# A change to a kernel

A Trainium2 kernel in raw Bass. Each change is traced through the code before it is run; then its result is given, and at the end why.

## The inputs

From the reference program:

~~~python
kernel_name = 'mk_conv_attn_hybrid_d4_conv_nchw512_r4_16571d'
~~~

The reference program's inputs, by name, type and shape:

~~~text
x: float32 [16, 128, 16, 16]
L0_conv_memory: float32 [256, 128]
L1_conv_w1: float32 [384, 128]
L1_conv_b1: float32 [384]
L1_conv_wa: float32 [128, 128]
L1_conv_ba: float32 [128]
L1_conv_wb: float32 [384, 128]
L1_conv_bb: float32 [384]
L1_conv_w2: float32 [128, 128]
L1_conv_b2: float32 [128]
L2_attn_wq: float32 [128, 128]
L2_attn_wk: float32 [128, 128]
L2_attn_wv: float32 [128, 128]
L2_attn_wo: float32 [128, 16]
L2_ffn_gate_w: float32 [16, 128]
L2_ffn_wg: float32 [16, 512, 128]
L2_ffn_wu: float32 [16, 512, 128]
L2_ffn_wd: float32 [16, 128, 512]
L2_ffn_swg: float32 [256, 128]
L2_ffn_swu: float32 [256, 128]
L2_ffn_swd: float32 [128, 256]
L3_attn_w_qkv: float32 [384, 128]
L3_attn_w_out: float32 [128, 128]
L3_ffn_W_router: float32 [128, 8]
L3_ffn_W1: float32 [8, 128, 512]
L3_ffn_b1: float32 [8, 512]
L3_ffn_W2: float32 [8, 512, 128]
L3_ffn_b2: float32 [8, 128]
~~~

## The kernel

This version passes the check below. Parts that the changes do not touch are left out, as marked.

~~~python
from contextlib import ExitStack
import concourse.bass as bass
from concourse import mybir
import numpy as np
F32 = mybir.dt.float32
BF16 = mybir.dt.bfloat16
I32 = mybir.dt.int32
U32 = mybir.dt.uint32
ALU = mybir.AluOpType
ACT = mybir.ActivationFunctionType
AX = mybir.AxisListType
P = 128
C = 128
B, HH, WW = 16, 16, 16
T = HH * WW
NT = B * T // P
MEM = 256
NH, HD = 8, 16
BH = B * NH
class Space:
    def __init__(self, nc, ctx, spent):
        self.nc, self.ctx, self.spent = nc, ctx, spent
        self.sems = []
        ctx.callback(self.give_back)
    def sb(self, name, shape, dt=F32):
        return self.ctx.enter_context(self.nc.sbuf_tensor(name, shape, dt))
    def ps(self, name, shape, dt=F32):
        return self.ctx.enter_context(self.nc.psum_tensor(name, shape, dt))
    def sem(self, name):
        self.sems.append(self.nc.alloc_semaphore(name))
        return self.sems[-1]
    def give_back(self):
        self.spent += self.sems
# ... lines 34 to 77 left out
        def _(sp):
            sp.dma_start(mem_rows[:], memory.rearrange("(m p) c -> p m c", p=P)).then_inc(mem_in, 16)
            for i in range(4):
                sp.dma_start(keep.xc[:, 4 * i:4 * i + 4, :],
                             x[4 * i:4 * i + 4].rearrange("b c h w -> c b (h w)")).then_inc(x_in[i], 16)
        @block.gpsimd
        def _(pool):
            pool.memset(keep.ident[:], 0.0).then_inc(const_ready, 1)
            pool.memset(keep.group4[:], 0.25).then_inc(const_ready, 1)
            pool.memset(keep.ones[:], 1.0).then_inc(const_ready, 1)
            pool.wait_ge(const_ready, 3)
            pool.affine_select(out=keep.ident[:], in_=keep.ident[:], compare_op=ALU.not_equal, fill=1.0,
                               base=0, pattern=[[-1, P]], channel_multiplier=1).then_inc(const_ready, 1)
            v = keep.group4[:].rearrange("p (g k) -> p g k", k=4)
            pool.affine_select(out=v, in_=v, compare_op=ALU.is_ge, fill=0.0,
                               base=0, pattern=[[-4, 32], [0, 4]], channel_multiplier=1).then_inc(const_ready, 1)
            pool.wait_ge(const_ready, 5)
            pool.affine_select(out=v, in_=v, compare_op=ALU.is_ge, fill=0.0,
                               base=3, pattern=[[4, 32], [0, 4]], channel_multiplier=-1).then_inc(const_ready, 1)
        @block.scalar
        def _(act):
            act.wait_ge(mem_len, 2)
            act.activation(mem_norm[:, 2:4], mem_norm[:, 0:2], ACT.Sqrt).then_inc(mem_len, 1)
            norm_scalar(act, g)
        @block.vector
        def _(dve):
            dve.wait_ge(mem_in, 16)
            for m in range(2):
                dve.tensor_tensor_reduce(mem_sq[:, m, :], mem_rows[:, m, :], mem_rows[:, m, :], 1.0, 0.0,
                                         ALU.mult, ALU.add, mem_norm[:, m:m + 1]).then_inc(mem_len, 1)
            dve.wait_ge(mem_len, 3)
            dve.tensor_scalar(mem_norm[:, 0:2], mem_norm[:, 2:4], 1e-12, None, ALU.max).then_inc(mem_len, 1)
            dve.wait_ge(mem_len, 4)
            dve.reciprocal(mem_norm[:, 2:4], mem_norm[:, 0:2]).then_inc(mem_len, 1)
            dve.wait_ge(mem_len, 5)
            for m in range(2):
                dve.tensor_scalar(mem_rows[:, m, :], mem_rows[:, m, :], mem_norm[:, 2 + m:3 + m], None,
                                  ALU.mult).then_inc(mem_step, 1)
            for i in range(4):
                dve.wait_ge(x_in[i], 16)
                with dve.Fori(4 * i, 4 * i + 4) as b:
                    dve.bn_stats(keep.bn[:, b, :], keep.xc[:, b, :]).then_inc(bn_done, 1)
            dve.wait_ge(mem_turned, 1)
            dve.tensor_copy(keep.mem_t[:], ps_mem[:, 0:MEM]).then_inc(mem_step, 1)
            dve.wait_ge(bn_done, B)
            norm_vector(dve, g, keep)
        @block.tensor
        def _(pe):
            pe.wait_ge(const_ready, 6)
            pe.wait_ge(mem_step, 2)
            for m in range(2):
                last = pe.transpose(ps_mem[:, m * P:(m + 1) * P], mem_rows[:, m, :], keep.ident[:])
            last.then_inc(mem_turned, 1)
            norm_tensor(pe, g, keep)
class norm_space:
    def __init__(self, nc, s, name):
        self.mv = s.sb(name + "_mv", [P, B, 2])
        self.both = s.sb(name + "_both", [P, 2, B])
        self.sq = s.sb(name + "_sq", [P, B])
        self.group = s.sb(name + "_group", [P, 2, B])
        self.gvar = s.sb(name + "_gvar", [P, B])
        self.gstd = s.sb(name + "_gstd", [P, B])
        self.ps = s.ps(name + "_ps", [P, 512])
        self.aggregated = s.sem(name + "_aggregated")
        self.channel = s.sem(name + "_channel")
        self.summed = s.sem(name + "_summed")
        self.step = s.sem(name + "_step")
        self.rstd = s.sem(name + "_rstd")
# ... lines 146 to 205 left out
        def _(act):
            def norm(b, u, early):
                if not early:
                    act.wait_ge(similar, b - 1)
                act.activation(xn[:, u].rearrange("p a b -> p (a b)"), keep.xc[:, b, :], ACT.Identity,
                               bias=keep.shift[:, bass.ds(b, 1)], scale=keep.rstd[:, bass.ds(b, 1)]).then_inc(normed, 1)
            def square(b, u, early):
                act.wait_ge(normed, b + 1)
                if not early:
                    act.wait_ge(similar, b - 1)
                act.activation(sq[:, u], xn[:, u], ACT.Square).then_inc(squared, 1)
            def length_out(b, u, early):
                act.wait_ge(similar, b + 1)
                if not early:
                    act.wait_ge(least_ready, b - 1)
                act.activation(length[:, u, :], ps_len[u][:, 0:2], ACT.Sqrt).then_inc(len_ready, 1)
            lagged(act, B, 2, [(3, length_out), (1, square), (0, norm)])
            norm_scalar(act, g)
        @block.tensor
        def _(pe):
            def compare(b, u, early):
                pe.wait_ge(squared, b + 1)
                if not early:
                    pe.wait_ge(indexed, 2 * (b - 1))
                    pe.wait_ge(len_ready, b - 1)
                for h in range(2):
                    pe.matmul(ps_sim[u][:, h, :], xn[:, u, h, :], keep.mem_t[:], start=True, stop=True)
                for h in range(2):
                    last = pe.matmul(ps_len[u][:, h:h + 1], sq[:, u, h, :], keep.ones[:, 0:1], start=True, stop=True)
                last.then_inc(similar, 1)
            def turn(b, u, early):
                pe.wait_ge(masked, 2 * b + 2)
                if not early:
                    pe.wait_ge(added, b - 1)
                for h in range(2):
                    last = pe.transpose(ps_row[u][:, h * P:(h + 1) * P], rowm[:, u, h, :], keep.ident[:])
                last.then_inc(turned, 1)
            lagged(pe, B, 2, [(7, turn), (2, compare)])
            norm_tensor(pe, g, keep)
        @block.gpsimd
        def _(pool):
            def gather(b, u, early):
                pool.wait_ge(indexed, 2 * b + 2)
                if not early:
                    pool.wait_ge(masked, 2 * (b - 1))
                pool.sem_inc(keep.waited)
                for h in range(2):
                    pool.indirect_dma_start(row[:, u, h, :], None, memory,
                                            bass.IndirectOffsetOnAxis(where[:, u, h, 0:1], 0)).then_inc(gathered[2 * u + h], 16)
            pool.memset(zero[:], 0.0).then_inc(zeroed, 1)
            lagged(pool, B, 2, [(4, gather)])
        @block.sync
        def _(sp):
            rows = xs_dram.rearrange("(a p b) c -> a p (b c)", p=P, b=8)
            sp.wait_ge(zeroed, 1)
            for i in range(rows.shape[0]):
                sp.dma_start(rows[i], zero[:]).then_inc(slots_stored, 16)
            sp.wait_ge(slots_stored, 16 * rows.shape[0])
# ... lines 264 to 310 left out
    def __init__(self, keep):
        self.bn, self.rstd, self.shift = keep.bn, keep.rstd2, keep.shift2
SHIFTS = [(0, 1), (2, 1), (1, 0), (1, 2), (1, 1)]
DOWN, UP, RIGHT, LEFT, STAY = range(5)
BRANCH_SHIFT = [[DOWN, UP, RIGHT, LEFT], [RIGHT, LEFT, DOWN, UP], [STAY] * 4]
GATE_OF_SHIFT = [0, 0, 1, 1, 2]
Q = 32
# ... lines 318 to 360 left out
        def _(sp):
            for dst, src in ((w1t[:], w1_t), (wat[:], wa_t), (wbt[:], wb_t), (keep.w2t[:], w2_t),
                             (b1s[:], b1), (bas[:], ba),
                             (bbs[:], bb), (b2s[:], b2)):
                sp.dma_start(dst, src).then_inc(w_in, 16)
            sp.wait_ge(zeroed, 1)
            for k in range(2):
                for q in range(4):
                    sp.dma_start(keep.w1s[Q * q:Q * q + Q, BRANCH_SHIFT[k][q], :],
                                 w1_rows[k * C + Q * q:k * C + Q * q + Q, :]).then_inc(rows_in, 16)
            sp.dma_start(keep.w1s[:, STAY, :], w1_rows[2 * C:3 * C, :]).then_inc(rows_in, 16)
            sp.wait_ge(rows_in, 16 * 9)
        @block.gpsimd
        def _(pool):
            pool.memset(keep.w1s[:], 0.0).then_inc(zeroed, 1)
        @block.scalar
        def _(act):
            with act.Fori(0, B) as b:
                act.activation(pad[:, b, 1:17, 1:17], keep.xc[:, b, :].rearrange("p (h w) -> p h w", w=WW),
                               ACT.Identity, bias=keep.shift2[:, bass.ds(b, 1)],
                               scale=keep.rstd2[:, bass.ds(b, 1)]).then_inc(padded, 1)
            act.wait_ge(hid_ps, 1)
            act.activation(hidden[:], ps_hid[:, 0:B], ACT.Gelu, bias=bas[:, 0:1]).then_inc(hid_sb, 1)
            act.wait_ge(soft, 6)
            act.activation(gate[:], hat[:], ACT.Exp).then_inc(exped, 1)
# ... lines 386 to 437 left out
        def _(pe):
            pe.wait_ge(w_in, 16 * 8)
            pe.wait_ge(summed, 11)
            for q in range(4):
                for k in range(3):
                    last = pe.matmul(ps_pool[Q * q:Q * q + Q, 0:B], w1t[:, k * C + Q * q:k * C + Q * q + Q],
                                     sums[:, BRANCH_SHIFT[k][q], :], start=(k == 0), stop=(k == 2))
            last.then_inc(pool_ps, 1)
            pe.wait_ge(pool_sb, 3)
            pe.matmul(ps_hid[:, 0:B], wat[:], pooled[:], start=True, stop=True).then_inc(hid_ps, 1)
            pe.wait_ge(hid_sb, 1)
            for k in range(3):
                last = pe.matmul(ps_hat[:, k * B:(k + 1) * B], wbt[:, k * C:(k + 1) * C], hidden[:], start=True, stop=True)
            last.then_inc(hat_ps, 1)
            pe.wait_ge(soft, 18)
            pe.matmul(ps_bias[:, 0:B], keep.w2t[:], mixed[:], start=True, stop=True).then_inc(bias_ps, 1)
def shifted_convolution(nc, top, keep):
    with ExitStack() as ctx:
# ... lines 456 to 467 left out
        turned = s.sem("cv_turned")
        stored = s.sem("cv_stored")
        counted = s.sem("cv_counted")
        block = ctx.enter_context(nc.Block())
        @block.vector
        def _(dve):
            def gate(b, u, early):
                if not early:
                    dve.wait_ge(joined, b - 1)
                for k in range(3):
                    dve.tensor_scalar(w2g[:, u, k, :], keep.w2t[:], keep.gate[:, k, bass.ds(b, 1)], None,
                                      ALU.mult).then_inc(gated, 1)
            def add(b, u, early):
                dve.wait_ge(shifted, b + 1)
                if not early:
                    dve.wait_ge(turned, b - 1)
                dve.scalar_tensor_tensor(xnew[:, u].rearrange("p a b -> p (a b)"), ps_z[u][:, 0:T],
                                         keep.zbias[:, bass.ds(b, 1)], keep.xc[:, b, :], ALU.add, ALU.add).then_inc(added, 1)
            def count(b, u, early):
                dve.wait_ge(stored, b + 1)
                for h in range(2):
                    dve.bn_stats(keep.tbn[:, 2 * b + h, :], keep.t[:, 2 * b + h, :]).then_inc(counted, 1)
            lagged(dve, B, 2, [(7, count), (4, add), (0, gate)])
        @block.scalar
        def _(act):
            def copy(b, u, early):
                act.wait_ge(joined, b + 1)
                if not early:
                    act.wait_ge(shifted, b - 1)
                act.activation(both[:, u, 0:4, :], ps_both[u][:, 0, :].rearrange("p (a b) -> p a b", b=C), ACT.Copy).then_inc(copied, 1)
                act.activation(both[:, u, 4, :], ps_both[u][:, 1, 0:C], ACT.Copy).then_inc(copied, 1)
            def store(b, u, early):
                act.wait_ge(turned, b + 1)
                act.activation(keep.t[:, bass.ds(2 * b, 2), :], ps_t[u][:, 0:T].rearrange("p (a b) -> p a b", b=C),
                               ACT.Copy).then_inc(stored, 1)
            lagged(act, B, 2, [(6, store), (2, copy)])
        @block.tensor
        def _(pe):
# ... lines 506 to 521 left out
            def turn(b, u, early):
                pe.wait_ge(added, b + 1)
                if not early:
                    pe.wait_ge(stored, b - 1)
                for h in range(2):
                    last = pe.transpose(ps_t[u][:, h * P:(h + 1) * P], xnew[:, u, h, :], keep.ident[:])
                last.then_inc(turned, 1)
            lagged(pe, B, 2, [(5, turn), (3, shift), (1, join)])
class TokenNorm:
    def __init__(self, s, keep, name, first=0, end=NT, eps=1e-5):
        self.keep, self.first, self.end, self.eps = keep, first, end, eps
        self.mv = s.sb(name + "_mv", [P, end - first, 2])
        self.var = s.sb(name + "_var", [P, end - first])
        self.aggregated = s.sem(name + "_aggregated")
        self.varied = s.sem(name + "_varied")
        self.rooted = s.sem(name + "_rooted")
        self.inverted = s.sem(name + "_inverted")
        self.ready = s.sem(name + "_ready")
# ... lines 540 to 553 left out
def soft_projections(nc, top, wqkv, wo, q_dram, keep):
    NG = 3 * NH
# ... lines 556 to 594 left out
        def _(sp):
            sp.dma_start(w[:], wqkv).then_inc(w_in, 16)
            sp.dma_start(wos[:], wo).then_inc(w_in, 16)
            for i in range(4):
                sp.wait_ge(unpacked, 3 * NT // 4 * (i + 1))
                part = slice(i * B * T // 4, (i + 1) * B * T // 4)
                sp.dma_start(q_dram[:, part], q_t[:, part]).then_inc(q_out, 16)
            sp.wait_ge(q_out, 64)
# ... lines 603 to 684 left out
            def turn(j, u, early):
                pe.wait_ge(normed, j + 1)
                if not early:
                    pe.wait_ge(xt_ready, j - 1)
                pe.transpose(ps_x[u][:, 0:P], xn[:, u, :], keep.ident[:]).then_inc(turned, 1)
# ... lines 690 to 709 left out
QUARTER = 64
GROUP = 4
NGROUP = T // GROUP
PER_Q = QUARTER // GROUP
ZR = 3
QX = 3
PAIRS = B // 2
def rosa_attention(nc, top, q_dram, keep):
    with ExitStack() as ctx:
# ... lines 719 to 768 left out
        U = len(units)
# ... lines 770 to 772 left out
        def by_dve(n):
            return units[n][0] is None or units[n][0] < PER_Q
# ... lines 775 to 780 left out
        def units_at(g):
            return [n for n in range(U) if units[n][0] == g]
        def items_before(q):
            return sum(units[n][0] is None or units[n][0] < PER_Q * q for n, _ in items)
# ... lines 785 to 900 left out
                act.wait_ge(bias_ready, g + 1)
                for i in range(GROUP):
                    n = GROUP * g + i + 1
                    act.activation(z[:, g % ZR, i, 0:n], z[:, g % ZR, i, 0:n], ACT.Exp, bias=bias[:, g % 2, i:i + 1],
                                   scale=10.0).then_inc(exped, 1)
            for n in range(B):
                hold(n, 0)
            act.wait_ge(cleared, 3)
            for g in range(NGROUP):
                if g >= 2:
                    back(g - 2)
                for n in units_at(g):
                    for k in units[n][3]:
                        hold(n, k)
                exp(g)
            back(NGROUP - 2)
            back(NGROUP - 1)
        @block.vector
        def _(dve):
            def scan(r):
                g, i = divmod(r, GROUP)
                nk = chunks[g // PER_Q]
                if i == 0:
                    dve.wait_ge(row_turned, g + 1)
                if r == 0:
                    dve.wait_ge(cleared, 3)
                else:
                    dve.wait_ge(scanned, r)
                if r >= 2:
                    dve.wait_ge(peaked, r - 1)
                at = i * nk * P
                dve.scalar_tensor_tensor(y[:, r % 2, 1:r + 2], y[:, (r + 1) % 2, 0:r + 1], 1.0,
                                         ps_row[g % 2][:, at // 512, at % 512:at % 512 + r + 1],
                                         ALU.add, ALU.mult).then_inc(scanned, 1)
            def add_prior(r):
                g, i = divmod(r, GROUP)
                if i == 0 and g >= ZR:
                    dve.wait_ge(back_turned, back_no[g - ZR, chunks[(g - ZR) // PER_Q] - 1] + 1)
                if i == 0 and g >= 2:
                    dve.wait_ge(exped, GROUP * (g - 1))
                dve.wait_ge(prior_ready, r + 1)
                dve.wait_ge(scanned, r + 1)
                dve.tensor_tensor_reduce(z[:, g % ZR, i, 0:r + 1], y[:, r % 2, 1:r + 2], prior[:, r % 4, 0:r + 1],
                                         1.0, -3.0e38, ALU.add, ALU.max, peak[:, g % 2, i:i + 1]).then_inc(peaked, 1)
            def back(g):
                q = g // PER_Q
                for k in range(chunks[q]):
                    no = back_no[g, k]
                    if no % 2 == 1:
                        dve.wait_ge(back_turned, no + 1)
                        r = GROUP * g % QUARTER
                        dve.tensor_copy(held[place[q][k]][:, r:r + GROUP, :].rearrange("p a b -> p (a b)"),
                                        ps_back[1][:]).then_inc(back_dve, 1)
            def scale(q, m):
                n = PAIRS * q + m
                rows = slice(QUARTER * (q % 2), QUARTER * (q % 2) + QUARTER)
                sums = sum_buffer(q, m)[rows, 0:2 * NH * (HD + 1)].rearrange("p (i h d) -> p i h d", i=2, d=HD + 1)
                dve.wait_ge(summed, n + 1)
                dve.reciprocal(inv[rows, n % 2], sums[:, :, :, HD]).then_inc(inverted, 1)
                dve.wait_ge(inverted, n + 1)
                if n >= 2:
                    dve.wait_ge(added, n - 1)
                dve.tensor_tensor(o[rows, n % 2], sums[:, :, :, 0:HD],
                                  inv[rows, n % 2, :, :, None].to_broadcast([QUARTER, 2, NH, HD]), ALU.mult).then_inc(scaled, 1)
            def count(q, m):
                if q % 2 == 0:
                    return
                dve.wait_ge(added, PAIRS * q + m + 1)
                for b in (2 * m, 2 * m + 1):
                    j = 2 * b + q // 2
                    dve.bn_stats(keep.tbn[:, j, :], keep.t[:, j, :]).then_inc(counted, 1)
            for n in range(B):
                spread(dve, n, qx_dve)
            for n in units_at(0):
                spread(dve, n, qx_dve)
            for g in range(NGROUP):
                for i in range(GROUP):
                    scan(GROUP * g + i)
                    if g or i:
                        add_prior(GROUP * g + i - 1)
                    if i == 0 and g:
                        dve.wait_ge(peaked, GROUP * g)
                        dve.tensor_scalar(bias[:, (g - 1) % 2, :], peak[:, (g - 1) % 2, :], -10.0, None, ALU.mult).then_inc(bias_ready, 1)
                    if i == 1:
                        for q, m in (sums_at(g - 1) if g else []):
                            scale(q, m)
                if g >= 2:
                    back(g - 2)
                for q, m in (sums_at(g - 3) if g >= 3 else []):
                    count(q, m)
                for n in units_at(g + 1):
                    if by_dve(n):
                        spread(dve, n, qx_dve)
            add_prior(T - 1)
            dve.wait_ge(peaked, T)
            dve.tensor_scalar(bias[:, (NGROUP - 1) % 2, :], peak[:, (NGROUP - 1) % 2, :], -10.0, None, ALU.mult).then_inc(bias_ready, 1)
            back(NGROUP - 2)
            back(NGROUP - 1)
            for q, m in last_sums:
                scale(q, m)
                if m:
                    count(q, m - 1)
            count(3, PAIRS - 1)
        @block.sync
        def _(sp):
            for n in range(U):
                _, q, b, _ = units[n]
                if n >= 4:
                    wait_spread(sp, n - 4)
                at = T * b + QUARTER * q
                sp.dma_start(q_in[:, n % 4, :], q_dram[:, at:at + QUARTER]).then_inc(q_loaded[n % 4], 16)
        @block.gpsimd
        def _(pool):
            def position(r):
                if r >= 4:
                    pool.wait_ge(peaked, r - 3)
                pool.tensor_scalar(prior[:, r % 4, 0:r + 1], iota[:, 0:r + 1], 1.0 / (r + 1), None, ALU.mult).then_inc(prior_ready, 1)
            def add(q, m):
                n = PAIRS * q + m
                rows = slice(QUARTER * (q % 2), QUARTER * (q % 2) + QUARTER)
                pool.wait_ge(prior_ready, priors)
                pool.wait_ge(qx_pool, expanded)
                pool.wait_ge(scaled, n + 1)
                j = 4 * m + q // 2
                at = keep.t[rows, j:j + 3:2, :].rearrange("p i (h d) -> p i h d", d=HD)
                pool.tensor_tensor(at, at, o[rows, n % 2], ALU.add).then_inc(added, 1)
            pool.memset(z[:].rearrange("p a b c -> p (a b c)"), 0.0).then_inc(cleared, 1)
            pool.memset(y[:].rearrange("p a b -> p (a b)"), 0.0).then_inc(cleared, 1)
            pool.iota(iota_i, pattern=[[1, T]], base=0, channel_multiplier=0).then_inc(iota_ready, 1)
            pool.wait_ge(iota_ready, 1)
            pool.tensor_copy(iota[:], iota_i).then_inc(iota_ready, 1)
            pool.wait_ge(iota_ready, 2)
            pool.memset(bias[:].rearrange("p a b -> p (a b)"), 0.0).then_inc(cleared, 1)
            for r in range(GROUP):
                position(r)
            for g in range(NGROUP):
                if g + 1 < NGROUP:
                    for i in range(GROUP):
                        position(GROUP * (g + 1) + i)
                for n in units_at(g + 1):
                    if not by_dve(n):
                        spread(pool, n, qx_pool)
                priors = min(GROUP * (g + 2), T)
                expanded = sum(not by_dve(n) and units[n][0] <= g + 1 for n in range(U))
                for q, m in (sums_at(g - 1) if g else []):
                    add(q, m)
                    pool.wait_ge(added, PAIRS * q + m + 1)
            for q, m in last_sums:
                add(q, m)
                pool.wait_ge(added, PAIRS * q + m + 1)
TOPK = 2
LOT = 4
HID = 512
KC = HID // P
SLOTS = 80 * P
XR = 4
class Moe:
    def __init__(self, s, name, experts, swiglu):
        self.name, self.n, self.swiglu = name, experts, swiglu
        self.tiles = (B * T * TOPK // P + experts) // 2 * 2
        self.up = [s.sb(f"{name}_up{i}", [P, experts, HID]) for i in range(2 if swiglu else 1)]
        self.down = s.sb(f"{name}_down", [P, experts, KC, C])
        if not swiglu:
            self.b1 = s.sb(f"{name}_b1", [P, experts, KC])
            self.b2 = s.sb(f"{name}_b2", [P, experts, C])
        self.slot = s.sb(f"{name}_slot", [P, NT, TOPK], U32)
        self.weight = s.sb(f"{name}_weight", [P, TOPK, NT])
        self.of_tile = s.sb(f"{name}_of_tile", [P, self.tiles], I32)
        self.up_in = [s.sem(f"{name}_up_in{i}") for i in range(2)]
        self.down_in = s.sem(f"{name}_down_in")
def load_experts(sp, m, up, down, b1=None, b2=None):
    half = m.n // 2
    for lot in range(2):
        part = slice(lot * half, (lot + 1) * half)
        for dst, src in zip(m.up, up):
            sp.dma_start(dst[:, part], src[:, part]).then_inc(m.up_in[lot], 16)
        sp.dma_start(m.down[:, part], down[:, part]).then_inc(m.down_in, 16)
    if b1 is not None:
        sp.dma_start(m.b1[:], b1).then_inc(m.down_in, 16)
        sp.dma_start(m.b2[:], b2[None, :, :].to_broadcast([P, m.n, C])).then_inc(m.down_in, 16)
def route(nc, top, m, router, loads, xn, keep):
    E, N = m.n, NT * m.n
    name = m.name
    with ExitStack() as ctx:
        s = Space(nc, ctx, keep.spent)
        def sb(what, shape, dt=F32):
            return s.sb(f"{name}_{what}", shape, dt)
        def sem(what):
            return s.sem(f"{name}_{what}")
        w = sb("router", [P, E])
        xt = sb("xt", [P, 2, LOT, P])
        lg = sb("lg", [P, NT, E])
        low = sb("low", [P, NT, E])
        pick = [sb(f"pick{k}", [P, NT, E]) for k in range(TOPK)]
        both = sb("both", [P, NT, E])
        tmp = sb("tmp", [P, NT, E])
        run = [sb(f"run{i}", [P, E, NT]) for i in range(2)]
        own = sb("own", [P, E, NT])
        at = sb("at", [P, NT])
        inv = sb("inv", [P, NT])
        idx = sb("idx", [P, NT])
        slot_f = sb("slot_f", [P, NT, TOPK])
        order_i = sb("order_i", [P, E], I32)
        order = sb("order", [P, E])
        number_i = sb("number_i", [P, m.tiles], I32)
        number = sb("number", [P, m.tiles])
        before = sb("before", [P, P])
        count = sb("count", [P, E])
        whole_i = sb("whole_i", [P, E], I32)
        whole = sb("whole", [P, E])
        end = [sb(f"end{i}", [P, E]) for i in range(2)]
        first = sb("first", [P, E])
        passed = sb("passed", [P, m.tiles, E])
        of_f = sb("of_f", [P, m.tiles])
        norm_of = TokenNorm(s, keep, name + "_norm")
        ps_x = [s.ps(f"{name}_ps_x{i}", [P, 512]) for i in range(2)]
        ps_l = [s.ps(f"{name}_ps_l{i}", [P, 512]) for i in range(2)]
        ps_in = s.ps(f"{name}_ps_in", [P, 512])
        ps_all = s.ps(f"{name}_ps_all", [P, 512])
        w_in, const = sem("w_in"), sem("const")
        normed, turned, xt_ready, logits, lg_ready = (sem(x) for x in ("normed", "turned", "xt_ready", "logits", "lg_ready"))
        step, exped, ranked = sem("step"), sem("exped"), sem("ranked")
        block = ctx.enter_context(nc.Block())
        @block.sync
        def _(sp):
            sp.dma_start(w[:], router).then_inc(w_in, 16)
            loads(sp)
        @block.gpsimd
        def _(pool):
            pool.memset(before[:], 1.0).then_inc(const, 1)
            pool.iota(order_i[:], pattern=[[1, E]], base=-64, channel_multiplier=0).then_inc(const, 1)
            pool.iota(number_i[:], pattern=[[1, m.tiles]], base=0, channel_multiplier=0).then_inc(const, 1)
            pool.wait_ge(const, 3)
            pool.affine_select(out=before[:], in_=before[:], compare_op=ALU.is_gt, fill=0.0, base=0,
                               pattern=[[1, P]], channel_multiplier=-1).then_inc(const, 1)
            pool.tensor_copy(order[:], order_i[:]).then_inc(const, 1)
            pool.tensor_copy(number[:], number_i[:]).then_inc(const, 1)
        @block.scalar
        def _(act):
            def norm(j, u, early):
                act.activation(xn[:, j, :], keep.t[:, j, :], ACT.Identity, bias=keep.tshift[:, bass.ds(j, 1)],
                               scale=keep.tscale[:, bass.ds(j, 1)]).then_inc(normed, 1)
            norm_of.root(act)
            act.wait_ge(norm_of.ready, 1)
            in_turn(act, NT, 2, norm)
            act.wait_ge(step, 2)
            act.activation(lg[:], lg[:], ACT.Exp).then_inc(exped, 1)
        @block.tensor
        def _(pe):
            def turn(n):
                pe.wait_ge(normed, LOT * (n + 1))
                if n >= 2:
                    pe.wait_ge(xt_ready, n - 1)
                for i in range(LOT):
                    last = pe.transpose(ps_x[n % 2][:, i * P:(i + 1) * P], xn[:, LOT * n + i, :], keep.ident[:])
                last.then_inc(turned, 1)
            def project(n):
                pe.wait_ge(xt_ready, n + 1)
                if n >= 2:
                    pe.wait_ge(lg_ready, n - 1)
                for i in range(LOT):
                    last = pe.matmul(ps_l[n % 2][:, i * E:(i + 1) * E], xt[:, n % 2, i, :], w[:], start=True, stop=True)
                last.then_inc(logits, 1)
            pe.wait_ge(w_in, 16)
            for n in range(NT // LOT):
                turn(n)
                if n:
                    project(n - 1)
            project(NT // LOT - 1)
            pe.wait_ge(ranked, 1)
            pe.wait_ge(const, 6)
            pe.matmul(ps_in[:, 0:N], before[:], both[:].rearrange("p a b -> p (a b)"), start=True, stop=True).then_inc(ranked, 1)
            pe.matmul(ps_all[:, 0:N], keep.ones[:], both[:].rearrange("p a b -> p (a b)"), start=True, stop=True).then_inc(ranked, 1)
        @block.vector
        def _(dve):
            def x_out(n, u, early):
                dve.wait_ge(turned, n + 1)
                if not early:
                    dve.wait_ge(logits, n - 1)
                dve.tensor_copy(xt[:, u].rearrange("p a b -> p (a b)"), ps_x[u][:]).then_inc(xt_ready, 1)
            def logits_out(n, u, early):
                dve.wait_ge(logits, n + 1)
                dve.tensor_copy(lg[:, bass.ds(LOT * n, LOT), :],
                                ps_l[u][:, 0:LOT * E].rearrange("p (a b) -> p a b", b=E)).then_inc(lg_ready, 1)
            norm_of.collect(dve)
            norm_of.finish(dve)
            lagged(dve, NT // LOT, 2, [(0, x_out), (1, logits_out)])
            dve.wait_ge(lg_ready, NT // LOT)
            dve.wait_ge(const, 6)
            done = [0]
            def then(ins):
                ins.then_inc(step, 1)
                done[0] += 1
                dve.wait_ge(step, done[0])
            def over(v):
                return v[:, :, None].to_broadcast([P, NT, E])
            orders = order[:, None, :].to_broadcast([P, NT, E])
            then(dve.tensor_reduce(at[:], lg[:], AX.X, ALU.max))
            then(dve.tensor_tensor(lg[:], lg[:], over(at), ALU.subtract))
            dve.wait_ge(exped, 1)
            then(dve.tensor_reduce(at[:], lg[:], AX.X, ALU.add))
            then(dve.reciprocal(inv[:], at[:]))
            then(dve.tensor_tensor(lg[:], lg[:], over(inv), ALU.mult))
            for k in range(TOPK):
                then(dve.tensor_reduce(m.weight[:, k, :], lg[:], AX.X, ALU.max))
                then(dve.tensor_tensor(tmp[:], lg[:], over(m.weight[:, k, :]), ALU.is_equal))
                then(dve.tensor_tensor(low[:], tmp[:], orders, ALU.mult))
                then(dve.tensor_reduce(idx[:], low[:], AX.X, ALU.min))
                then(dve.tensor_tensor(pick[k][:], orders, over(idx), ALU.is_equal))
                if k == 0:
                    then(dve.scalar_tensor_tensor(lg[:], pick[0][:], -4.0, lg[:], ALU.mult, ALU.add))
# ... lines 1212 to 1238 left out
                                   own[:].rearrange("p e j -> p j e"), ALU.add))
            for k in range(TOPK):
                then(dve.tensor_tensor(tmp[:], both[:], pick[k][:], ALU.mult))
                then(dve.tensor_reduce(slot_f[:, :, k], tmp[:], AX.X, ALU.add))
            then(dve.tensor_copy(m.slot[:], slot_f[:]))
            then(dve.tensor_tensor(passed[:], number[:, :, None].to_broadcast([P, m.tiles, E]),
                                   ends[:, None, :].to_broadcast([P, m.tiles, E]), ALU.is_ge))
            then(dve.tensor_reduce(of_f[:], passed[:], AX.X, ALU.add))
            then(dve.tensor_scalar(of_f[:], of_f[:], float(E - 1), None, ALU.min))
            then(dve.tensor_copy(m.of_tile[:], of_f[:]))
def dispatch(nc, top, m, xs_dram, xn, shared, keep):
    with ExitStack() as ctx:
        s = Space(nc, ctx, keep.spent)
        sent = [s.sem(f"{m.name}_sent{i}") for i in range(4)]
        if shared is not None:
            up, down = shared
            H = up.shape[1] // 2
            HC = H // P
            ws = s.sb("sh_up", [P, 2 * H])
            wd = s.sb("sh_down", [P, HC, C])
            xs = s.sb("sh_xs", [P, 2, C])
            xt = s.sb("sh_xt", [P, 2, P])
            act_g = s.sb("sh_act", [P, 2, H])
            hid = s.sb("sh_hid", [P, 2, H])
            ht = s.sb("sh_ht", [P, 2, HC, P])
            ps_x = [s.ps(f"sh_ps_x{i}", [P, 512]) for i in range(2)]
            ps_u = [s.ps(f"sh_ps_u{i}", [P, 512]) for i in range(2)]
            ps_h = [s.ps(f"sh_ps_h{i}", [P, 512]) for i in range(2)]
            ps_y = [s.ps(f"sh_ps_y{i}", [P, 512]) for i in range(2)]
            w_in, staged, turned, xt_ready, upped, silued, multiplied, h_turned, ht_ready, downed, added = (
                s.sem("sh_" + x) for x in ("w_in", "staged", "turned", "xt_ready", "upped", "silued", "multiplied",
                                           "h_turned", "ht_ready", "downed", "added"))
        block = ctx.enter_context(nc.Block())
        @block.gpsimd
        def _(pool):
            for j in range(NT):
                for k in range(TOPK):
                    n = TOPK * j + k
                    pool.indirect_dma_start(xs_dram, bass.IndirectOffsetOnAxis(m.slot[:, j, k:k + 1], 0),
                                            xn[:, j, :], None).then_inc(sent[n % 4], 16)
            for i in range(4):
                pool.wait_ge(sent[i], 16 * NT * TOPK // 4)
        if shared is None:
            return
        @block.sync
        def _(sp):
            sp.dma_start(ws[:], up).then_inc(w_in, 16)
            sp.dma_start(wd[:], down).then_inc(w_in, 16)
        @block.scalar
        def _(act):
            def stage(j, u, early):
                if not early:
                    act.wait_ge(turned, j - 1)
                act.activation(xs[:, u, :], xn[:, j, :], ACT.Copy).then_inc(staged, 1)
            def silu(j, u, early):
                act.wait_ge(upped, j + 1)
                if not early:
                    act.wait_ge(multiplied, j - 1)
                act.activation(act_g[:, u, :], ps_u[u][:, 0:H], ACT.Silu).then_inc(silued, 1)
            def h_out(j, u, early):
                act.wait_ge(h_turned, j + 1)
                if not early:
                    act.wait_ge(downed, j - 1)
                act.activation(ht[:, u], ps_h[u][:, 0:H].rearrange("p (a b) -> p a b", b=P), ACT.Copy).then_inc(ht_ready, 1)
            lagged(act, NT, 2, [(0, stage), (4, silu), (6, h_out)])
        @block.vector
        def _(dve):
            def x_out(j, u, early):
                dve.wait_ge(turned, j + 1)
                if not early:
                    dve.wait_ge(upped, j - 1)
                dve.tensor_copy(xt[:, u, :], ps_x[u][:, 0:P]).then_inc(xt_ready, 1)
            def multiply(j, u, early):
                dve.wait_ge(silued, j + 1)
                if not early:
                    dve.wait_ge(h_turned, j - 1)
                dve.tensor_tensor(hid[:, u, :], act_g[:, u, :], ps_u[u][:, H:2 * H], ALU.mult).then_inc(multiplied, 1)
            def add(j, u, early):
                dve.wait_ge(downed, j + 1)
                dve.tensor_tensor(keep.t[:, j, :], keep.t[:, j, :], ps_y[u][:, 0:C], ALU.add).then_inc(added, 1)
            lagged(dve, NT, 2, [(2, x_out), (4, multiply), (8, add)])
        @block.tensor
        def _(pe):
            def turn(j, u, early):
                pe.wait_ge(staged, j + 1)
                if not early:
                    pe.wait_ge(xt_ready, j - 1)
                pe.transpose(ps_x[u][:, 0:P], xs[:, u, :], keep.ident[:]).then_inc(turned, 1)
            def up_(j, u, early):
                pe.wait_ge(xt_ready, j + 1)
                if not early:
                    pe.wait_ge(multiplied, j - 1)
                pe.matmul(ps_u[u][:, 0:2 * H], xt[:, u, :], ws[:], start=True, stop=True).then_inc(upped, 1)
            def turn_h(j, u, early):
                pe.wait_ge(multiplied, j + 1)
                if not early:
                    pe.wait_ge(ht_ready, j - 1)
                for k in range(HC):
                    last = pe.transpose(ps_h[u][:, k * P:(k + 1) * P], hid[:, u, k * P:(k + 1) * P], keep.ident[:])
                last.then_inc(h_turned, 1)
            def down_(j, u, early):
                pe.wait_ge(ht_ready, j + 1)
                if not early:
                    pe.wait_ge(added, j - 1)
                for k in range(HC):
                    last = pe.matmul(ps_y[u][:, 0:C], ht[:, u, k, :], wd[:, k, :], start=(k == 0), stop=(k == HC - 1))
                last.then_inc(downed, 1)
            pe.wait_ge(w_in, 32)
            lagged(pe, NT, 2, [(1, turn), (3, up_), (5, turn_h), (7, down_)])
def again(j, depth):
    return not isinstance(j, int) or j >= depth
def experts(nc, top, m, xs_dram, ys_dram, keep):
    name, M = m.name, m.tiles
    with ExitStack() as ctx:
        s = Space(nc, ctx, keep.spent)
        xin = s.sb(f"{name}_xin", [P, XR, C])
        xt = s.sb(f"{name}_ext", [P, 2, P])
        w_up = [s.sb(f"{name}_w_up{i}", [P, 2, HID]) for i in range(len(m.up))]
        act_g = s.sb(f"{name}_act", [P, 2, HID])
        ht = s.sb(f"{name}_ht", [P, 2, KC, P])
        yout = s.sb(f"{name}_yout", [P, XR, C])
        ps_x = [s.ps(f"{name}_eps_x{i}", [P, 512]) for i in range(2)]
        ps_y = [s.ps(f"{name}_eps_y{i}", [P, 512]) for i in range(2)]
        ps_up = [[s.ps(f"{name}_eps_up{k}_{i}", [P, 512]) for i in range(2)] for k in range(len(m.up))]
        loaded = [s.sem(f"{name}_loaded{i}") for i in range(XR)]
        stored = [s.sem(f"{name}_stored{i}") for i in range(XR)]
        placed = [s.sem(f"{name}_placed{i}") for i in range(len(m.up))]
        turned, xt_ready, upped, silued, ht_ready, downed, y_ready = (
            s.sem(f"{name}_e_" + x) for x in ("turned", "xt_ready", "upped", "silued", "ht_ready", "downed", "y_ready"))
        block = ctx.enter_context(nc.Block())
        ht_steps = 1 if m.swiglu else KC
        def expert(eng, j):
            return eng.value_load(m.of_tile[0:1, bass.ds(j, 1)], min_val=0, max_val=m.n - 1)
        def weights_in(eng):
            for lot in range(2):
                eng.wait_ge(m.up_in[lot], 16 * len(m.up))
            eng.wait_ge(m.down_in, 16 * (2 if m.swiglu else 4))
        @block.sync
        def _(sp):
            def load(j, u, early):
                if not early:
                    sp.wait_ge(turned, j - XR + 1)
                sp.dma_start(xin[:, u, :], xs_dram[bass.ds(j * P, P), :]).then_inc(loaded[u], 16)
            in_turn(sp, M, XR, load)
        @block.gpsimd
        def _(pool):
            def store(j, u, early):
                pool.wait_ge(y_ready, j + 1)
                pool.dma_start(ys_dram[bass.ds(j * P, P), :], yout[:, u, :]).then_inc(stored[u], 16)
            in_turn(pool, M, XR, store)
            for u in range(XR):
                pool.wait_ge(stored[u], 16 * M // XR)
        @block.tensor
        def _(pe):
            def turn(j, u, early):
                pe.wait_ge(loaded[u], 4 * (j - u) + 16)
                if again(j, 2):
                    pe.wait_ge(xt_ready, j - 1)
                pe.transpose(ps_x[u % 2][:, 0:P], xin[:, u, :], keep.ident[:]).then_inc(turned, 1)
            def up(j, u, early):
                pe.wait_ge(xt_ready, j + 1)
                for sem in placed:
                    pe.wait_ge(sem, j + 1)
                if again(j, 2):
                    pe.wait_ge(ht_ready, ht_steps * (j - 1))
                for ps, w in zip(ps_up, w_up):
                    for k in range(KC):
                        last = pe.matmul(ps[u % 2][:, k * P:(k + 1) * P], w[:, u % 2, k * P:(k + 1) * P], xt[:, u % 2, :],
                                         start=True, stop=True)
                last.then_inc(upped, 1)
            def down(j, u, early):
                e = expert(pe, j)
                pe.wait_ge(ht_ready, ht_steps * (j + 1))
                if again(j, 2):
                    pe.wait_ge(y_ready, j - 1)
                for k in range(KC):
                    last = pe.matmul(ps_y[u % 2][:, 0:C], ht[:, u % 2, k, :], m.down[:, e, k, :], start=(k == 0), stop=(k == KC - 1))
                last.then_inc(downed, 1)
            weights_in(pe)
            lagged(pe, M, XR, [(0, turn), (2, up), (4, down)])
        @block.scalar
        def _(act):
            def place(j, u, early):
                e = expert(act, j)
                if again(j, 2):
                    act.wait_ge(upped, j - 1)
                act.activation(w_up[0][:, u % 2, :], m.up[0][:, e, :], ACT.Copy).then_inc(placed[0], 1)
            def silu(j, u, early):
                act.wait_ge(upped, j + 1)
                if again(j, 2):
                    act.wait_ge(ht_ready, j - 1)
                act.activation(act_g[:, u % 2, :], ps_up[0][u % 2][:], ACT.Silu).then_inc(silued, 1)
            weights_in(act)
            lagged(act, M, XR, ([(3, silu)] if m.swiglu else []) + [(1, place)])
        @block.vector
        def _(dve):
            def x_out(j, u, early):
                dve.wait_ge(turned, j + 1)
                if again(j, 2):
                    dve.wait_ge(upped, j - 1)
                dve.tensor_copy(xt[:, u % 2, :], ps_x[u % 2][:, 0:P]).then_inc(xt_ready, 1)
            def place(j, u, early):
                e = expert(dve, j)
                if again(j, 2):
                    dve.wait_ge(upped, j - 1)
                dve.tensor_copy(w_up[1][:, u % 2, :], m.up[1][:, e, :]).then_inc(placed[1], 1)
            def hidden(j, u, early):
                if not m.swiglu:
                    e = expert(dve, j)
                dve.wait_ge(silued if m.swiglu else upped, j + 1)
                if again(j, 2):
                    dve.wait_ge(downed, j - 1)
                if m.swiglu:
                    dve.tensor_tensor(ht[:, u % 2].rearrange("p a b -> p (a b)"), act_g[:, u % 2, :], ps_up[1][u % 2][:],
                                      ALU.mult).then_inc(ht_ready, 1)
                else:
                    for k in range(KC):
                        dve.tensor_scalar(ht[:, u % 2, k, :], ps_up[0][u % 2][:, k * P:(k + 1) * P],
                                          m.b1[:, bass.ds(e, 1), k], 0.0, ALU.add, ALU.max).then_inc(ht_ready, 1)
            def y_out(j, u, early):
                if not m.swiglu:
                    e = expert(dve, j)
                dve.wait_ge(downed, j + 1)
                if again(j, XR):
                    dve.wait_ge(stored[u], 4 * (j - u))
                if m.swiglu:
                    dve.tensor_copy(yout[:, u, :], ps_y[u % 2][:, 0:C]).then_inc(y_ready, 1)
                else:
                    dve.tensor_tensor(yout[:, u, :], ps_y[u % 2][:, 0:C], m.b2[:, e, :], ALU.add).then_inc(y_ready, 1)
            weights_in(dve)
            lagged(dve, M, XR, [(5, y_out), (1, x_out)] + ([(1, place)] if m.swiglu else []) + [(3, hidden)])
def fetch(pool, m, ys_dram, y, j, u, fetched):
    for k in range(TOPK):
        pool.indirect_dma_start(y[:, u, k, :], None, ys_dram[0:m.tiles * P, :],
                                bass.IndirectOffsetOnAxis(m.slot[:, j, k:k + 1], 0)).then_inc(fetched[u][k], 16)
def combine(nc, top, m, ys_dram, keep, tiles=NT, out=None):
    name = m.name
    with ExitStack() as ctx:
        s = Space(nc, ctx, keep.spent)
        y = s.sb(f"{name}_y", [P, 4, TOPK, C])
        fetched = [[s.sem(f"{name}_fetched{u}_{k}") for k in range(TOPK)] for u in range(4)]
        added = s.sem(f"{name}_added")
        counted = s.sem(f"{name}_counted")
        if out is not None:
            image = s.sb("out_image", [P, 4, T])
            ps_t = [s.ps(f"out_ps{i}", [P, 512]) for i in range(4)]
            turned = s.sem("out_turned")
            copied = s.sem("out_copied")
            stored = [s.sem(f"out_stored{i}") for i in range(4)]
        block = ctx.enter_context(nc.Block())
        @block.gpsimd
        def _(pool):
            for j in range(tiles):
                if j >= 4:
                    pool.wait_ge(added, TOPK * (j - 3))
                fetch(pool, m, ys_dram, y, j, j % 4, fetched)
        @block.vector
        def _(dve):
            def tile(j, u, early):
                for k in range(TOPK):
                    dve.wait_ge(fetched[u][k], 4 * (j - u) + 16)
                    if k or not isinstance(j, int) or j:
                        dve.wait_ge(added, TOPK * j + k)
                    dve.scalar_tensor_tensor(keep.t[:, j, :], y[:, u, k, :], m.weight[:, k, bass.ds(j, 1)],
                                             keep.t[:, j, :], ALU.mult, ALU.add).then_inc(added, 1)
                if out is None:
                    dve.wait_ge(added, TOPK * (j + 1))
                    dve.bn_stats(keep.tbn[:, j, :], keep.t[:, j, :]).then_inc(counted, 1)
            in_turn(dve, tiles, 4, tile)
        if out is None:
            return
        @block.tensor
        def _(pe):
            for b in range(B):
                pe.wait_ge(added, TOPK * 2 * (b + 1))
                if b >= 4:
                    pe.wait_ge(copied, b - 3)
                for h in range(2):
                    last = pe.transpose(ps_t[b % 4][:, h * P:(h + 1) * P], keep.t[:, 2 * b + h, :], keep.ident[:])
                last.then_inc(turned, 1)
        @block.scalar
        def _(act):
            def copy(b, u, early):
                act.wait_ge(turned, b + 1)
                if not early:
                    act.wait_ge(stored[u], 4 * (b - u))
                act.activation(image[:, u, :], ps_t[u][:, 0:T], ACT.Copy).then_inc(copied, 1)
            in_turn(act, B, 4, copy)
        @block.sync
        def _(sp):
            def store(b, u, early):
                sp.wait_ge(copied, b + 1)
                sp.dma_start(out[b].rearrange("c h w -> c (h w)"), image[:, u, :]).then_inc(stored[u], 16)
            in_turn(sp, B, 4, store)
            for u in range(4):
                sp.wait_ge(stored[u], 16 * B // 4)
UN = 6
def timetable(eng, parts):
    most = max(lag + (UN - 1 if each else 0) for lag, each, _ in parts)
    span = 2 * UN
    first = -(-(most + span) // span) * span
    def step(base, u, static):
        for lag, each, body in parts:
            ahead, i = divmod(u - lag, UN)
            if not each and i:
                continue
            if static:
                if 0 <= ahead < B:
                    body(ahead, i, ahead % 2, ahead < 2)
            else:
                body(base + ahead, i, ahead % 2, False)
    for n in range(first):
        step(0, n, True)
    with eng.Fori(first // span, B // 2) as k:
        for u in range(span):
            step(2 * k, u, False)
    for n in range(B * UN, B * UN + most + 1):
        step(0, n, True)
EARLY = 12
LATE = NT - EARLY
def causal_attention(nc, top, wqk, wv, wout, m, ys_dram, keep):
    with ExitStack() as ctx:
        s = Space(nc, ctx, keep.spent)
        wqk_s = s.sb("c_wqk", [P, 2 * C])
        wv_s = s.sb("c_wv", [P, C])
        wout_s = s.sb("c_wout", [P, C])
        ident_b = s.sb("c_ident_b", [P, P], BF16)
        mask = s.sb("c_mask", [P, 2, 512], BF16)
        xn = s.sb("c_xn", [P, 2, 2, C])
        xt = s.sb("c_xt", [P, 2, T])
        q = s.sb("c_q", [P, 2, T])
        k_ = s.sb("c_k", [P, 2, T])
        kx = s.sb("c_kx", [P, 2, NH, T])
        vx = s.sb("c_vx", [P, 2, 2, NH, HD + 1])
        peak = s.sb("c_peak", [P, 2, 4])
        e = s.sb("c_e", [P, 3, 512])
        pt = s.sb("c_pt", [P, 2, 512])
        inv = s.sb("c_inv", [P, 2, 2 * NH])
        on = s.sb("c_on", [P, 2, 2 * NH, HD])
        ot = s.sb("c_ot", [P, 2, 2, P])
        ps_x = s.ps("c_ps_x", [P, 512])
        ps_qk = s.ps("c_ps_qk", [P, 512])
        ps_v = s.ps("c_ps_v", [P, 512])
        ps_o = s.ps("c_ps_o", [P, 512])
        ps_s = [s.ps(f"c_ps_s{i}", [P, 512]) for i in range(2)]
        ps_t = [s.ps(f"c_ps_t{i}", [P, 512]) for i in range(2)]
        (w_in, const, normed, turned, xt_ready, qk_done, v_done, qk_out, v_out, kx_ready, scored, peaked, centred,
         exped, e_turned, back_act, back_dve, weighed, inverted, o_ready, o_turned, ot_ready, y_done, added) = (
            s.sem("c_" + x) for x in ("w_in", "const", "normed", "turned", "xt_ready", "qk_done", "v_done", "qk_out",
                                      "v_out", "kx_ready", "scored", "peaked", "centred", "exped", "e_turned",
                                      "back_act", "back_dve", "weighed", "inverted", "o_ready", "o_turned",
                                      "ot_ready", "y_done", "added"))
        counted = s.sem("c_counted")
        rows = s.sb("c_rows", [P, 4, TOPK, C])
        fetched = [[s.sem(f"c_fetched{u}_{k}") for k in range(TOPK)] for u in range(4)]
        taken = s.sem("c_taken")
        late_counted = s.sem("c_late_counted")
        early_norm = TokenNorm(s, keep, "norm3", 0, EARLY)
        late_norm = TokenNorm(s, keep, "norm3_late", EARLY, NT)
        block = ctx.enter_context(nc.Block())
        def unit(i):
            return (0, 4 * i, 4, P) if i < 2 else (1, 2 * (i - 2), 2, T)
        def least(b, n):
            return min(b + n, B) if isinstance(b, int) else b + n
        @block.sync
        def _(sp):
            for dst, src in ((wqk_s, wqk), (wv_s, wv), (wout_s, wout)):
                sp.dma_start(dst[:], src).then_inc(w_in, 16)
        @block.gpsimd
        def _(pool):
            pool.tensor_copy(ident_b[:], keep.ident[:]).then_inc(const, 1)
            pool.memset(mask[:].rearrange("p a b -> p (a b)"), 0.0).then_inc(const, 1)
            pool.memset(vx[:].rearrange("p a b c d -> p (a b c d)"), 1.0).then_inc(const, 1)
            pool.wait_ge(const, 3)
            pool.affine_select(out=mask[:, 0, :].rearrange("p (a b) -> p a b", b=P), in_=mask[:, 0, :].rearrange("p (a b) -> p a b", b=P),
                               compare_op=ALU.is_ge, fill=-1e30, base=0, pattern=[[0, 4], [-1, P]],
                               channel_multiplier=1).then_inc(const, 1)
            pool.affine_select(out=mask[:, 1, :].rearrange("p (a b) -> p a b", b=T), in_=mask[:, 1, :].rearrange("p (a b) -> p a b", b=T),
                               compare_op=ALU.is_ge, fill=-1e30, base=P, pattern=[[0, 2], [-1, T]],
                               channel_multiplier=1).then_inc(const, 1)
# ... lines 1619 to 1816 left out
def hybrid(nc, a, out):
    q_dram = nc.dram_tensor("q_scratch", [P, B * T], F32, kind="Internal").ap()
    xs_dram = nc.dram_tensor("xs_scratch", [SLOTS, C], F32, kind="Internal").ap()
    ys_dram = nc.dram_tensor("ys_scratch", [SLOTS, C], F32, kind="Internal").ap()
# ... lines 1821 to 1874 left out
def kernel(x, L0_conv_memory, L1_conv_w1, L1_conv_b1, L1_conv_wa, L1_conv_ba, L1_conv_wb, L1_conv_bb, L1_conv_w2,
# ... lines 1876 to 1903 left out
    given = {n: nc.dram_tensor("in_" + n, v.shape, mybir.dt.from_np(v.dtype), kind="ExternalInput").ap()
             for n, v in arrays.items()}
    out = nc.dram_tensor("out", [B, C, HH, WW], F32, kind="ExternalOutput").ap()
# ... lines 1907 to 1910 left out
~~~

## The check

Each version is built for the chip and then run in the instruction-level simulator with its race detector on. The run must end, and the outputs must be finite and agree with the reference within bounds. A version can fail by a data race, a semaphore race, a deadlock, NaN or inf, wrong values, a read of memory that it has not written, or a refusal by the build. The simulator fills memory that was never written with NaN and refuses most reads of bytes that still belong to an earlier tile.

## Change 1, to the kernel above

~~~diff
--- before.py
+++ after.py
@@ -1053,7 +1053,7 @@
 HID = 512
 KC = HID // P
 SLOTS = 80 * P
-XR = 4
+XR = 8
 class Moe:
     def __init__(self, s, name, experts, swiglu):
         self.name, self.n, self.swiglu = name, experts, swiglu
@@ -1391,7 +1391,7 @@
         @block.tensor
         def _(pe):
             def turn(j, u, early):
-                pe.wait_ge(loaded[u], 4 * (j - u) + 16)
+                pe.wait_ge(loaded[u], 16 // XR * (j - u) + 16)
                 if again(j, 2):
                     pe.wait_ge(xt_ready, j - 1)
                 pe.transpose(ps_x[u % 2][:, 0:P], xin[:, u, :], keep.ident[:]).then_inc(turned, 1)
@@ -1460,7 +1460,7 @@
                     e = expert(dve, j)
                 dve.wait_ge(downed, j + 1)
                 if again(j, XR):
-                    dve.wait_ge(stored[u], 4 * (j - u))
+                    dve.wait_ge(stored[u], 16 // XR * (j - u))
                 if m.swiglu:
                     dve.tensor_copy(yout[:, u, :], ps_y[u % 2][:, 0:C]).then_inc(y_ready, 1)
                 else:
~~~

### Trace

1. Hunks.
 - `XR = 4` becomes `XR = 8`. This resizes `xin` and `yout` to `[P, 8, C]`, makes eight `loaded` and eight `stored` semaphores, and changes the period of every `in_turn` and `lagged` call in `experts`.
 - In `turn`, the wait on `loaded[u]` becomes `16 // XR * (j - u) + 16`.
 - In `y_out`, the wait on `stored[u]` becomes `16 // XR * (j - u)`.

2. Load counts. `sp.dma_start(xin[:, u, :], ...).then_inc(loaded[u], 16)` runs with u = j mod 8. Now `16 // XR` is 2.
 - j = 0 waits for 16, the first load of slot 0.
 - j = 8, u = 0 waits for 2*8 + 16 = 32, the second load.
 - j = 35, u = 3 waits for 2*32 + 16 = 80, the fifth load of slot 3 (j = 3, 11, 19, 27, 35).

 Could two loads on one semaphore mix their partial increments? The load of j = 8 first waits for `turned` at j - XR + 1 = 1. The transpose of tile 0 has then completed, and it had itself waited for all 16 increments. One transfer is in flight per semaphore. The Trainium skill's DMA page warns about exactly that sharing, and this gate prevents it.

3. Reuse of `xin`. Load j overwrites the slot of tile j - 8. The wait on `turned` at j - 7 means transposes 0 to j - 8 are done. The literal in that line is `XR`, so it scales.

4. Store counts. `pool.dma_start(... yout[:, u, :]).then_inc(stored[u], 16)`, while `y_out` waits when `again(j, XR)`.
 - j = 7 does not wait, since slot 7 is fresh.
 - j = 8 waits for 16, the store of tile 0.
 - j = 39, u = 7 waits for 64, the stores of tiles 7, 15, 23 and 31.

 The store of j follows `y_ready` at j + 1, which follows that wait, so again one transfer per semaphore is in flight.

5. PSUM and two-deep buffers. `ps_x[u % 2]`, `xt[:, u % 2]`, `ps_y[u % 2]`, `w_up` and `ht` use parity. Does u mod 2 still equal j mod 2? Eight is even, so it does. Their guards use `again(j, 2)` and single-step counters with no XR in them.

6. End of the loop. `pool.wait_ge(stored[u], 16 * M // XR)` needs M/8 stores in every slot. M is `(B * T * TOPK // P + experts) // 2 * 2` = (64 + E) rounded to even.
 - E = 8 gives 72: nine stores each, 144, and the wait is 16*72//8 = 144.
 - E = 16 gives 80: ten each, 160 against 160.
 - E = 4 gives 68, which does not divide by 8.

 Which E holds? The expert counts are set in `hybrid`, which is partly left out. The old wait of 4*M needed M divisible by 4, so with an even E the candidates are 4, 8, 12 and 16. `SLOTS = 80 * P` matches M = 80 for the largest layer, and its zeroing splits into 10 blocks of 1024 rows. Nothing printed shows 68 or 76.

7. Short trips through `lagged`. The greatest lag is 5, under 8; `route` already uses a greatest lag of 1 with period 2, so this order of lag and period is not new in kind. The body of `lagged` is left out, so how it treats a remainder is unseen. With M = 72 or 80 there is none.

8. Operands and dynamic waits. `16 // XR` is a Python integer 2, multiplying the same `j - u` that 4 multiplied. No operand changes engine or memory.

9. Value loads. `expert` runs twice per j on the vector queue when `m.swiglu` is false, so the unrolled body has 16 instead of 8. Whether the registers are recycled is not printed; the static trips already repeat the same call.

10. Space and semaphores. Each of `xin` and `yout` grows from 4*128*4 = 2048 to 4096 bytes, together 4 KiB per partition. The whole total cannot be formed from the printed lines. Eight more semaphores are allotted per `experts` call, and `give_back` hands them to `keep.spent`; the reuse code is left out.

11. Weighing. Both changed waits agree with the ring depth, and the remaining XR lines scale. The riskiest new access is the overwrite of `xin` slot u by load j, closed by `sp.wait_ge(turned, j - XR + 1)`; for `yout` it is the `stored[u]` wait. The one open danger is a layer whose tile count is not a multiple of 8. The printed sizes lean towards 72 and 80, so the forecast is a pass, with a failure from such a tile count as the leading alternative.

Verdict before the run: it passes the check (chance of passing: 70 in 100).

### Result

The version passed the check.

## Why change 1 passed

A near version deadlocked:

~~~text
DeadlockException: Deadlock detected!
simulate(): machine quiescent with 6 timeline(s) still parked — deadlock:
  Core 0: PE waits for SP, SP waits for PE.
  The program has branches, so an instruction said to be still to come may never run.
  Core 0: PE is stuck at I-10319 (EventSemaphore, just before kernel.py:1397): m2_loaded0 (Sem134) is 32 and must be >= 48. SP I-9867 (DMACopy, kernel.py:1381) adds 16 on each pass of its loop, and SP is stuck in that loop at I-19942.
[cut]
~~~

From that version to this one:

~~~diff
--- before.py
+++ after.py
@@ -1392,5 +1392,5 @@
         def _(pe):
             def turn(j, u, early):
-                pe.wait_ge(loaded[u], 4 * (j - u) + 16)
+                pe.wait_ge(loaded[u], 16 // XR * (j - u) + 16)
                 if again(j, 2):
                     pe.wait_ge(xt_ready, j - 1)
@@ -1461,5 +1461,5 @@
                 dve.wait_ge(downed, j + 1)
                 if again(j, XR):
-                    dve.wait_ge(stored[u], 4 * (j - u))
+                    dve.wait_ge(stored[u], 16 // XR * (j - u))
                 if m.swiglu:
                     dve.tensor_copy(yout[:, u, :], ps_y[u % 2][:, 0:C]).then_inc(y_ready, 1)
~~~

It holds because the per-slot counters agree with the ring depth. A slot is used once in `XR` tiles and each transfer adds 16, so a wait for the current load must rise by 16/XR per tile: 16 // 8 = 2. At j = 8, `16 // XR * (j - u) + 16` asks for 32, the two loads slot 0 has had. The rule comes from the code, and the message confirms it.

The near version kept `4 * (j - u) + 16`. At j = 8 that asks for 48, while tiles 0 and 8 give `m2_loaded0` only 32, the values in the message. A third load of slot 0 is tile 16, which needs `turned` at 16 - 8 + 1 = 9, and tile 8's transpose would be the ninth. So PE waits for SP and SP for PE.

The old `stored` line was wrong likewise: at j = 8 it asks for 32 with one store, 16, made. PE stops first, so no run shows that failure (not run).

`sp.wait_ge(turned, j - XR + 1)` and `16 * M // XR` already scale with the constant. The last one needs tiles to divide evenly over eight slots; the pass fits that.

On a chip. No chip run of this version is shown, and a pass in the simulator leaves that open.

The trace in hindsight. The forecast was right. Steps 2 and 4 decided it: the recounted waits are 16, 32 and 80 for `loaded`, 16 and 64 for `stored`, and each equals the increments made by then. Step 3 closes the overwrite of `xin`: `turned` at j - 7 covers tiles 0 to j - 8. Step 6's sums are right (72 gives 144, 80 gives 160), and the result settles that the final wait is met. Steps 7, 9 and 10 left `lagged`, the registers and the space total unseen; the pass settles these for the build and the simulator.

To carry over. When a ring of buffers with one semaphore per slot changes depth, recompute the per-tile factor in every wait written as a literal (16 divided by the depth), and check that the tile count divides by the new depth for the final per-slot wait.
